# A change to a kernel

A Trainium2 kernel in Tile for eight cores. Each change is traced through the code before it is run; then its result is given, and at the end why.

## The inputs

From the reference program:

~~~python
kernel_name = 'mk_sandwich_d1_jaxref_r8_477394'
~~~

The reference program's inputs, by name, type and shape, before any split over the cores:

~~~text
L0_attn_x: bfloat16 [1, 2048, 256]
L0_attn_w_qkv: bfloat16 [256, 768]
L0_attn_w_o: bfloat16 [256, 256]
L0_ffn_ln_w: bfloat16 [256]
L0_ffn_ff_ln_w: bfloat16 [256]
L0_ffn_wq: bfloat16 [256, 2048]
L0_ffn_wk: bfloat16 [256, 512]
L0_ffn_wv: bfloat16 [256, 512]
L0_ffn_wo: bfloat16 [2048, 256]
L0_ffn_gate_w: bfloat16 [256, 8]
L0_ffn_w1: bfloat16 [8, 256, 896]
L0_ffn_w3: bfloat16 [8, 256, 896]
L0_ffn_w2: bfloat16 [8, 896, 256]
~~~

## The kernel

This version passes the check below.

~~~python
import numpy as np
from contextlib import ExitStack
import concourse.bass as bass
import concourse.tile as tile
from concourse import mybir, masks
FP = mybir.dt.float32
BF = mybir.dt.bfloat16
HF = mybir.dt.float16
I32 = mybir.dt.int32
AF = mybir.ActivationFunctionType
OP = mybir.AluOpType
AX = mybir.AxisListType
GROUPS = [list(range(8))]
L1_SHIFT = -2.0
L1_MEAN, L1_HI = 2.0 ** -12, 1e9
L2_SHIFT = (-20.0, -65.0, -80.0)
L2_LO, L2_HI = 1e-30, 1e35
EPS = 1e-5
PIECES = ((9, 0, 32), (11, 32, 80), (12, 80, 128))
NR = 4
def input_shard_spec():
    return {}
def _tables():
    pos = (8 * np.arange(256)[None, :] + np.arange(8)[:, None]).astype(np.float32)
    inv1 = (1.0 / 10000.0 ** (np.arange(0, 16, 2, dtype=np.float32) / 16)).astype(np.float32)
    f1 = inv1[(np.arange(128) % 16) % 8]
    a1 = (pos[:, None, :] * f1[None, :, None]).astype(np.float32)
    t1 = np.stack([np.cos(a1), np.sin(a1)], axis=2)
    inv2 = (1000000.0 ** (-np.arange(0, 128, 2, dtype=np.float32) / 128)).astype(np.float32)
    f2 = inv2[np.arange(128) % 64]
    a2 = (pos[:, None, :] * f2[None, :, None]).astype(np.float32)
    sg = np.where(np.arange(128) < 64, 1.0, -1.0).astype(np.float32)[None, :, None]
    t2 = np.stack([np.cos(a2), np.sin(a2) * sg], axis=2)
    r = np.arange(128) // 16
    ik = np.arange(128) % 16
    m = np.zeros((8, 128, 4, 16), np.float32)
    for c in range(8):
        iq = np.arange(16)[None, :]
        ok = (ik[:, None] < iq) | ((ik[:, None] == iq) & (r[:, None] <= c))
        m[c] = np.where(ok, 0.0, -60000.0)[:, None, :]
    hm = (np.arange(128)[:, None] // 16 == np.arange(8)[None, :]).astype(np.float32)
    kg = (128 * np.arange(4)[:, None, None] + np.arange(8)[None, :, None] + 8 * np.arange(16)[None, None, :]).reshape(-1)
    kg = np.broadcast_to(kg, (128, 512))
    qg = (8 * (np.arange(128)[None, :, None, None] + 128 * np.arange(2)[None, None, :, None])
          + np.arange(8)[:, None, None, None] - 512 * np.arange(4)[None, None, None, :]).reshape(8, 128, 8)
    c_ = np.ascontiguousarray
    return (c_(t1.reshape(8, 128, 512).astype(np.float32)), c_(t2.reshape(8, 128, 512).astype(np.float16)),
            c_(m.astype(np.float16)), c_(hm), c_(kg.astype(np.float16)), c_(qg.astype(np.float32)))
def kernel(tc, ins, outs):
    nc = tc.nc
    out = outs[0]
    t1, t2, mk, hm, kg, qg = _tables()
    t1d = nc.inline_tensor(t1, name="rope1_tab")
    t2d = nc.inline_tensor(t2, name="rope2_tab")
    mkd = nc.inline_tensor(mk, name="mask_tab")
    hmd = nc.inline_tensor(hm, name="hm_tab")
    kgd = nc.inline_tensor(kg, name="key_tab")
    qgd = nc.inline_tensor(qg, name="query_tab")
    with ExitStack() as st:
        const = st.enter_context(tc.tile_pool(name="const", bufs=1))
        work = st.enter_context(tc.tile_pool(name="work", bufs=2))
        wpool = st.enter_context(tc.tile_pool(name="wts", bufs=NR))
        dram = st.enter_context(tc.tile_pool(name="dram", bufs=1, space=bass.MemoryType.DRAM))
        psA = st.enter_context(tc.tile_pool(name="psA", bufs=1, space=bass.MemoryType.PSUM))
        six = {}
        def banks(*pools):
            if "st" in six:
                six["st"].close()
            six["st"] = ExitStack()
            six["n"] = six.get("n", 0) + 1
            for (k, n) in pools:
                six[k] = six["st"].enter_context(tc.tile_pool(name=f"ps{k}{six['n']}", bufs=n,
                                                              space=bass.MemoryType.PSUM))
        banks(("S", 4), ("G", 2))
        st.callback(lambda: six["st"].close())
        TAG = dict(K1r0="kr", K1r1="kr1", wo2="kr", K1h0="kh0", K2h1="kh0",
                   kgt="kr1", kT21="kT20", v21="v20", qx0="qx0", qx1="qx1", QT1="qx0", wqkv="QT0", wrot="wv2", rt1="wk2")
        def kt_(shape, dt, name):
            return const.tile(shape, dt, name=name, tag=TAG.get(name, name))
        def pS(shape, dt=FP, name="s"):
            return six["S"].tile(shape, dt, name=name, tag="S")
        def pG(shape, dt=FP, name="g"):
            return six["G"].tile(shape, dt, name=name, tag="G")
        def pY(shape, dt=FP, name="y"):
            return psA.tile(shape, dt, name=name, tag="y")
        K1r = [kt_([128, 8, 256], HF, f"K1r{t}") for t in range(2)]
        K2r = [kt_([128, 8, 512], HF, f"K2r{t}") for t in range(2)]
        V1h = [kt_([128, 8, 272], HF, f"V1h{t}") for t in range(2)]
        V2h = [kt_([128, 8, 512], HF, f"V2h{t}") for t in range(2)]
        oall = [dram.tile([128, 8, 256], BF, name="oall0"), kt_([128, 8, 256], BF, "oall1")]
        fgr = const.tile([128, 8, 2], HF, name="fgr")
        opened = ExitStack()
        cc = opened.enter_context(tc.collective(
            replica_groups=GROUPS, sems=13,
            shared_outs=[x[:] for x in K1r + K2r + V1h + V2h + oall + [fgr]]))
        sems = list(cc.sems)
        inc = {}
        def bcast(i, dst, src, pattern):
            inc[i] = cc.remote_dma_broadcast_einops(dst, src, remote_sem=sems[i], repeat=pattern,
                                                     sizes={"k": 8} if "k" in pattern else None)
        def arrive(i, dst):
            cc.wait_inc(sems[i], inc[i], acquire=[dst])
        pid = nc.sync.partition_id()
        xo = kt_([128, 2, 256], BF, "xo")
        xv = ins["L0_attn_x"][0, :, :].rearrange("(t p c) d -> p t (c d)", p=128, c=8)
        nc.sync.dma_start(out=xo[:], in_=xv[:, :, bass.ds(pid * 256, 256)])
        wqkv = kt_([128, 2, 768], BF, "wqkv")
        nc.scalar.dma_start(out=wqkv[:], in_=ins["L0_attn_w_qkv"][:, :].rearrange("(k p) n -> p k n", p=128))
        rt1 = kt_([128, 2, 256], FP, "rt1")
        nc.sync.dma_start(out=rt1[:], in_=t1d[bass.ds(pid, 1), :, :].rearrange("o p (a i) -> p (o a) i", a=2))
        hmt = kt_([128, 8], FP, "hmt")
        nc.scalar.dma_start(out=hmt[:], in_=hmd[:, :])
        parity = kt_([128, 2], FP, "parity")
        nc.vector.tensor_reduce(out=parity[:], in_=hmt[:].rearrange("p (j two) -> p two j", two=2), axis=AX.X, op=OP.add)
        qx = [kt_([128, 2, 8, 128], HF, f"qx{t}") for t in range(2)]
        mask = kt_([128, 4, 16], HF, "mask")
        nc.sync.dma_start(out=mask[:], in_=mkd[bass.ds(pid, 1), :, :, :].rearrange("o p a i -> p (o a) i"))
        qgt = kt_([128, 8], FP, "qgt")
        nc.sync.dma_start(out=qgt[:], in_=qgd[bass.ds(pid, 1), :, :].rearrange("o p a -> p (o a)"))
        ident = kt_([128, 128], HF, "ident")
        masks.make_identity(nc, ident[:])
        identf = kt_([128, 128], FP, "identf")
        masks.make_identity(nc, identf[:])
        ones = kt_([128, 1], BF, "ones")
        nc.vector.memset(ones[:], 1.0)
        epst = kt_([128, 1], FP, "epst")
        nc.vector.memset(epst[:], EPS)
        early = work.tile([128, 1], FP, name="early")
        nc.scalar.activation(early[:], epst[:], AF.Sqrt)
        mhalf = kt_([128, 1], FP, "mhalf")
        nc.gpsimd.memset(mhalf[:], -0.5)
        def bn(src, mv):
            s6 = work.tile([128, 6], FP, name="s6")
            nc.vector.bn_stats(out=s6[:], in_=src)
            return nc.vector.bn_aggr(out=mv, in_=s6[:])
        def rsqrt_act(var_ap, nm):
            t = work.tile([128, 1], FP, name=f"sd_{nm}")
            nc.scalar.activation(t[:], var_ap, AF.Sqrt, bias=epst[:])
            r = work.tile([128, 1], FP, name=f"rs_{nm}")
            nc.vector.reciprocal(r[:], t[:])
            return r
        def rsqrt(var_ap, nm, eps=EPS, both=False):
            r = work.tile([128, 1], FP, name=f"rs_{nm}")
            t = work.tile([128, 1], FP, name="rv")
            nc.vector.tensor_scalar(t[:], var_ap, eps, None, OP.add)
            p = nc.gpsimd.tensor_tensor(r[:], t[:], mhalf[:], OP.pow)
            return (r, p) if both else r
        def transpose2(src, dst, pool, scale=None):
            p = pool([128, 2, 128], HF, "tp")
            for k in range(2):
                nc.tensor.transpose(p[:, k, :], src[:, k * 128:(k + 1) * 128], ident[:])
            if scale is None:
                nc.vector.tensor_copy(dst[:], p[:])
            else:
                for k in range(2):
                    q = nc.vector.tensor_scalar(dst[:, k, :], p[:, k, :], scale[:, k:k + 1], None, OP.mult)
                return q
        wrot = kt_([128, 2, 512], BF, "wrot")
        w4 = wqkv[:, :, 0:512].rearrange("p k (h two j) -> p k h two j", two=2, j=8)
        r4 = wrot[:].rearrange("p k (h two j) -> p k h two j", two=2, j=8)
        for t in range(2):
            nc.gpsimd.memset(qx[t][:].rearrange("p m h q -> p (m h q)"), 0.0)
        xnT, xns = [], []
        behind = None
        for t in range(2):
            mv = work.tile([128, 2], FP, name="mva")
            with ExitStack() as es:
                if behind is not None:
                    es.enter_context(tc.issue_after(behind.ins))
                behind = bn(xo[:, t, :], mv[:])
            r = rsqrt_act(mv[:, 1:2], "a")
            xn = work.tile([128, 256], HF, name="xn")
            nc.vector.tensor_scalar(xn[:], xo[:, t, :], mv[:, 0:1], r[:], OP.subtract, OP.mult)
            xt = kt_([128, 2, 128], HF, f"xnT{t}")
            xns.append((xn, xt))
        nc.scalar.activation(early[:], r[:], AF.Exp, scale=0.0)
        for k in range(2):
            nc.vector.tensor_scalar(r4[:, k, :, 0, :], w4[:, k, :, 1, :], -1.0, None, OP.mult)
            nc.vector.tensor_copy(r4[:, k, :, 1, :], w4[:, k, :, 0, :])
        wu = pG([128, 128], FP, "wu")
        for i in range(32):
            nc.tensor.matmul(wu[:], lhsT=ident[:], rhs=ident[:], start=True, stop=True)
        for (xn, xt) in xns:
            transpose2(xn, xt, pS)
            xnT.append(xt)
        def proj1(t, col0, dst, behind=None, tag=None):
            if tag is None:
                pp = [p([128, 2, 128], FP, "pp") for p in (pS, pG)]
            else:
                pt = psA.tile([128, 2, 2, 128], FP, name="pp", tag=tag)
                pp = [pt[:, i, :, :] for i in range(2)]
            for (i, w) in enumerate((wqkv, wrot)):
                for m in range(2):
                    for k in range(2):
                        nc.tensor.matmul(pp[i][:, m, :], lhsT=w[:, k, col0 + m * 128: col0 + (m + 1) * 128],
                                         rhs=xnT[t][:, k, :], start=(k == 0), stop=(k == 1))
            a = work.tile([128, 2, 128], HF, name="ra1")
            b = work.tile([128, 2, 128], HF, name="rb1")
            ts = slice(t * 128, (t + 1) * 128)
            with ExitStack() as es:
                if behind is not None:
                    es.enter_context(tc.issue_after(behind.ins))
                for (i, o) in enumerate((a, b)):
                    nc.vector.tensor_tensor(o[:], pp[i][:], rt1[:, i:i + 1, ts].to_broadcast([128, 2, 128]), OP.mult)
            return nc.vector.tensor_tensor(dst, a[:], b[:], OP.add)
        qT1 = [kt_([128, 2, 128], HF, f"qT1{t}") for t in range(2)]
        def expand_q(t):
            for j in range(4):
                rows = slice(32 * j, 32 * j + 32)
                for par in range(2):
                    o, i_, m_ = qx[t][rows, :, 2 * j + par, :], qT1[t][rows, :, :], parity[rows, par:par + 1]
                    if j % 2 == 0 or t == 1:
                        q = nc.vector.tensor_scalar(o, i_, m_, None, OP.mult)
                    else:
                        nc.scalar.activation(o, i_, AF.Copy, scale=m_)
            return q
        kT1, vaugs = [], []
        VPAT = "R (k i) f -> S (R i) k f"
        K1h = []
        def load_k1(t):
            K1 = kt_([128, 2, 8, 8, 16], HF, f"K1h{t}")
            K1h.append(K1)
            arrive(t, K1r[t][:])
            for m in range(2):
                c = nc.vector.tensor_copy(K1[:, m, :, :, :].rearrange("p k r i -> p r k i"),
                                          K1r[t][:, :, m * 128:(m + 1) * 128].rearrange("p r (k i) -> p r k i", i=16))
            return c
        for t in range(2):
            vaug = kt_([128, 16, 17], HF, f"vaug{t}")
            nc.vector.memset(vaug[:, :, 16:17], 1.0)
            kT = kt_([128, 256], HF, f"kT1{t}")
            kT1.append(kT)
            c = proj1(t, 256, kT[:].rearrange("p (m i) -> p m i", m=2), hold[0] if t else None, "y" if t else None)
            bcast(t, K1r[t][:], kT[:], "R p f -> S p R f")
            pv = pS([128, 256], FP, "pv")
            for k in range(2):
                nc.tensor.matmul(pv[:], lhsT=xnT[t][:, k, :], rhs=wqkv[:, k, 512:768], start=(k == 0), stop=(k == 1))
            nc.scalar.copy(vaug[:, :, 0:16], pv[:].rearrange("p (h d) -> p h d", d=16))
            vaugs.append(vaug)
            bcast(2 + t, V1h[t][:], vaug[:].rearrange("p h c -> p (h c)"), VPAT)
            if t == 0:
                proj1(t, 0, qT1[t][:], c)
                q0 = expand_q(0)
                with tc.issue_after(q0.ins):
                    hold = [load_k1(0)]
        wu = pG([128, 512], FP, "wu")
        for i in range(5):
            nc.tensor.matmul(wu[:], lhsT=xnT[1][:, 0, :], rhs=wrot[:, 0, :], start=True, stop=True)
        proj1(1, 0, qT1[1][:], c, "acc")
        expand_q(1)
        arrive(2, V1h[0][:])
        load_k1(1)
        arrive(3, V1h[1][:])
        thr = kt_([128, 2], FP, "thr")
        nc.gpsimd.tensor_scalar(thr[:], qgt[:].rearrange("p (t c) -> p t c", c=4)[:, :, 0], 1.0, L1_MEAN, OP.add, OP.mult)
        def wload(d, i):
            tc.add_manual_dep(nc.sync.dma_start(out=d, in_=i).ins, hold[0].ins.name,
                              mybir.DependencyInfo(mybir.DependencyClass.Sync, mybir.DependencyReason.DATA),
                              reason="behind an exchange of keys")
        wo1 = kt_([128, 2, 256], BF, "wo1")
        wload(wo1[:], ins["L0_attn_w_o"][:, :].rearrange("(k p) n -> p k n", p=128))
        rt2 = kt_([128, 2, 256], HF, "rt2")
        wload(rt2[:], t2d[bass.ds(pid, 1), :, :].rearrange("o p (a i) -> p (o a) i", a=2))
        lnw = kt_([128, 2], BF, "lnw")
        ffw = kt_([128, 2], BF, "ffw")
        with nc.allow_non_contiguous_dma(reason="tiny"):
            wload(lnw[:], ins["L0_ffn_ln_w"][:].rearrange("(k p) -> p k", p=128))
            wload(ffw[:], ins["L0_ffn_ff_ln_w"][:].rearrange("(k p) -> p k", p=128))
        wk2 = kt_([128, 2, 512], BF, "wk2")
        wq2 = kt_([128, 2, 2048], BF, "wq2")
        def load_qk2(dst, key, c):
            sg_ = work.tile([128, 2, 512], BF, name="wstage")
            wload(sg_[:], ins[key][:, c * 512:(c + 1) * 512].rearrange("(k p) n -> p k n", p=128))
            for k in range(2):
                nc.gpsimd.tensor_copy(
                    dst[:, k, c * 512:(c + 1) * 512].rearrange("p (h two j) -> p h two j", two=2, j=64),
                    sg_[:, k, :].rearrange("p (h j two) -> p h two j", two=2, j=64))
        load_qk2(wk2, "L0_ffn_wk", 0)
        load_qk2(wq2, "L0_ffn_wq", 0)
        wv2 = kt_([128, 2, 512], BF, "wv2")
        wload(wv2[:], ins["L0_ffn_wv"][:, :].rearrange("(k p) n -> p k n", p=128))
        gw = kt_([128, 2, 8], BF, "gw")
        wload(gw[:], ins["L0_ffn_gate_w"][:, :].rearrange("(k p) n -> p k n", p=128))
        lnf = kt_([128, 2], FP, "lnf")
        nc.vector.tensor_scalar(lnf[:], lnw[:], (1.0 + EPS) ** -0.5, None, OP.mult)
        fff = kt_([128, 2], FP, "fff")
        nc.vector.tensor_copy(fff[:], ffw[:])
        gwf = kt_([128, 2, 8], FP, "gwf")
        nc.vector.tensor_copy(gwf[:], gw[:])
        wo2 = kt_([128, 16, 256], BF, "wo2")
        wload(wo2[:], ins["L0_ffn_wo"][:, :].rearrange("(k p) n -> p k n", p=128))
        W = {}
        def load_expert(e):
            ab = wpool.tile([128, 2, 2, 896], BF, name="w13")
            c = wpool.tile([128, 7, 256], BF, name="w2")
            wload(ab[:, 0, :, :], ins["L0_ffn_w1"][e, :, :].rearrange("(k p) n -> p k n", p=128))
            wload(ab[:, 1, :, :], ins["L0_ffn_w3"][e, :, :].rearrange("(k p) n -> p k n", p=128))
            wload(c[:], ins["L0_ffn_w2"][e, :, :].rearrange("(k p) n -> p k n", p=128))
            W[e] = (ab[:, 0, :, :], ab[:, 1, :, :], c)
        Ss, Ps = {}, {}
        def steps(n, qk, ex, av, ahead=3, lag=1):
            for i in range(min(ahead, n)):
                q = qk(i)
                if i == 0:
                    yield q
            for i in range(n):
                ex(i)
                if i + ahead < n:
                    q = qk(i + ahead)
                if i >= lag:
                    av(i - lag)
                yield q
            for i in range(max(0, n - lag), n):
                av(i)
        def some(g, n):
            for _ in range(n):
                q = next(g)
            return q
        def rest(g):
            for _ in g:
                pass
        def q_lo(t, kt):
            return max(0, 16 * kt - 128 * t)
        NP = 16
        Pbig = [kt_([128, 8, 128], HF, f"P{i}") for i in range(NP // 2)]
        Pring = [Pbig[i // 2][:, 4 * (i % 2):4 * (i % 2) + 4, :] for i in range(NP)]
        zeros = [0] * NP
        pc = [0]
        def new_p(q0, zero_on=None):
            i = pc[0] % NP
            pc[0] += 1
            if zero_on is not None and zeros[i] < q0:
                zero_on.memset(Pring[i][:, :, zeros[i]:q0], 0.0)
                zeros[i] = q0
            zeros[i] = min(zeros[i], q0)
            return Pring[i][:]
        def new_p2(q0, zero_on):
            i = pc[0] % NP
            pc[0] += 2
            z = min(zeros[i:i + 2])
            if z < q0:
                zero_on.memset(Pbig[i // 2][:, :, z:q0], 0.0)
            zeros[i] = zeros[i + 1] = q0
            return Pbig[i // 2][:]
        def att1(t):
            O = []
            chunks = [(kt, m) for kt in range(8 * (t + 1)) for m in range(2)]
            last = 8 * (t + 1) - 1
            def qk(n):
                kt, m = chunks[n]
                q0 = q_lo(t, kt)
                S = pS([128, 8, 128], FP, "S1")
                diag = kt >= 8 * t
                for h0 in (0, 4):
                    q = nc.tensor.matmul(S[:, h0:h0 + 4, q0:128],
                                         lhsT=K1h[kt // 8][:, m, kt % 8, :, :].rearrange("p r i -> p (r i)"),
                                         rhs=qx[t][:, m, h0:h0 + 4, q0:128], start=True, stop=not diag,
                                         skip_group_check=True)
                    if diag:
                        nc.tensor.matmul(S[:, h0:h0 + 4, q0:q0 + 16], lhsT=ident[:], rhs=mask[:], start=False, stop=True,
                                         skip_group_check=True)
                Ss[t, n] = S
                return q
            def ex(n):
                kt, m = chunks[n]
                q0 = q_lo(t, kt)
                P = new_p2(q0, nc.gpsimd if t else nc.vector)
                nc.scalar.activation(P[:, :, q0:128], Ss.pop((t, n))[:, :, q0:128], AF.Exp, scale=0.25, bias=L1_SHIFT)
                Ps[t, n] = P
            def av(n):
                kt, m = chunks[n]
                P = Ps.pop((t, n))
                if n == 0:
                    O.append(psA.tile([128, 16, 17], FP, name="o1", tag="acc"))
                for hh in range(8):
                    h = m * 8 + hh
                    nc.tensor.matmul(O[0][:, h, :], lhsT=P[:, hh, :], rhs=V1h[kt // 8][:, kt % 8, h * 17:(h + 1) * 17],
                                     start=(kt == 0 and h == 0), stop=(kt == last and h == 15), skip_group_check=True)
            return O, steps(len(chunks), qk, ex, av, ahead=3)
        kgt = kt_([128, 512], HF, "kgt")
        def safe_rows(lhsT, kchunk, scale, qg4, av, l_out):
            def scores(c):
                S = pS([128, 512], FP, "Sx")
                nc.tensor.matmul(S[:], lhsT=lhsT, rhs=kchunk(c), start=True, stop=True)
                sm = work.tile([128, 512], FP, name="sm", tag="wstage")
                nc.vector.tensor_scalar(sm[:], kgt[:], qg4[:, c:c + 1], -1e30, OP.is_gt, OP.mult)
                nc.vector.tensor_tensor(sm[:], sm[:], S[:], OP.add)
                return sm
            mx = work.tile([128, 4], FP, name="mx")
            for c in range(4):
                nc.vector.reduce_max(out=mx[:, c:c + 1], in_=scores(c)[:], axis=AX.X)
            nm = work.tile([128, 1], FP, name="nm")
            nc.vector.reduce_max(out=nm[:], in_=mx[:], axis=AX.X)
            nc.vector.tensor_scalar(nm[:], nm[:], -scale, None, OP.mult)
            l4 = work.tile([128, 4], FP, name="l4")
            for c in range(4):
                P = Pring[2 * c][:].rearrange("p h q -> p (h q)")
                nc.scalar.activation(P, scores(c)[:], AF.Exp, scale=scale, bias=nm[:], accum_out=l4[:, c:c + 1])
                pt = pS([128, 4, 128], HF, "ptx")
                for kt in range(4):
                    nc.tensor.transpose(pt[:, kt, :], P[:, kt * 128:(kt + 1) * 128], ident[:])
                PT = Pring[2 * c + 1][:]
                nc.vector.tensor_copy(PT, pt[:])
                for kt in range(4):
                    av(c * 4 + kt, PT[:, kt, :])
            nc.vector.reduce_sum(out=l_out, in_=l4[:], axis=AX.X)
        banks(("S", 3))
        O1, a0 = att1(0)
        some(a0, 1 + 14)
        O1b, a1 = att1(1)
        next(a1)
        rest(a0)
        x1 = kt_([128, 2, 256], FP, "x1")
        xp = kt_([128, 2, 256], FP, "xp")
        mvc = kt_([128, 2, 2], FP, "mvc")
        off = kt_([128, 2], FP, "off")
        rr = kt_([128, 2], FP, "rr")
        okl = kt_([128, 2, 32], FP, "okl")
        K2h = [None, None]
        QT = [None, None]
        hTs = [None, None]
        def init_rr(t, behind):
            with tc.issue_after(behind.ins):
                vc = work.tile([128, 1], FP, name="v2_")
                nc.gpsimd.tensor_scalar(vc[:], mvc[:, t, 1:2], EPS, None, OP.add)
                return nc.gpsimd.tensor_tensor(rr[:, t:t + 1], vc[:], mhalf[:], OP.pow)
        def init_xp(t, behind):
            with tc.issue_after(behind.ins):
                nc.vector.tensor_scalar(xp[:, t, :], x1[:, t, :], mvc[:, t, 0:1], rr[:, t:t + 1], OP.subtract, OP.mult)
            nc.gpsimd.tensor_scalar(x1[:, t, :], x1[:, t, :], off[:, t:t + 1], None, OP.subtract)
        def rope4(dst, w, h0, hT, t, on_act, pool):
            p = pool([128, 4, 128], FP, "pq")
            for j in range(4):
                for k in range(2):
                    nc.tensor.matmul(p[:, j, :], lhsT=w[:, k, (h0 + j) * 128:(h0 + j + 1) * 128], rhs=hT[:, k, :],
                                     start=(k == 0), stop=(k == 1))
            src = p
            if on_act:
                src = work.tile([128, 4, 128], HF, name="rp")
                nc.scalar.copy(src[:], p[:])
            a = work.tile([128, 4, 128], HF, name="ra")
            b = work.tile([128, 4, 128], HF, name="rb")
            ts = slice(t * 128, (t + 1) * 128)
            nc.vector.tensor_tensor(a[:], src[:], rt2[:, 0:1, ts].to_broadcast([128, 4, 128]), OP.mult)
            for (lo, hi) in ((0, 64), (64, 0)):
                nc.vector.tensor_tensor(b[lo:lo + 64, :, :], src[hi:hi + 64, :, :],
                                        rt2[hi:hi + 64, 1:2, ts].to_broadcast([64, 4, 128]), OP.mult)
            return nc.vector.tensor_tensor(dst, a[:], b[:], OP.add)
        def chain(t, O, on_act, pool, safe=None):
            if safe is not None:
                at = safe
            else:
                l = O[:, :, 16]
                rl = work.tile([128, 16], FP, name="rl1")
                nc.vector.reciprocal(rl[:], l)
                at = work.tile([128, 256], HF, name="at")
                nc.vector.tensor_tensor(at[:].rearrange("p (h d) -> p h d", d=16), O[:, :, 0:16],
                                        rl[:].unsqueeze(2).to_broadcast([128, 16, 16]), OP.mult)
                ge = work.tile([128, 16], FP, name="ge1")
                nc.vector.tensor_scalar(ge[:], l, thr[:, t:t + 1], None, OP.is_ge)
                nc.vector.scalar_tensor_tensor(okl[:, t, 16:32], l, L1_HI, ge[:], OP.is_le, OP.mult)
            atT = work.tile([128, 2, 128], HF, name="atT")
            transpose2(at, atT, pool)
            po = pool([128, 256], FP, "po")
            for k in range(2):
                nc.tensor.matmul(po[:], lhsT=atT[:, k, :], rhs=wo1[:, k, :], start=(k == 0), stop=(k == 1))
            mvb = work.tile([128, 2], FP, name="mvb")
            bn(po[:], mvb[:])
            r = rsqrt(mvb[:, 1:2], "b")
            nc.vector.scalar_tensor_tensor(x1[:, t, :], po[:], r[:], xo[:, t, :], OP.mult, OP.add)
            nc.gpsimd.tensor_tensor(off[:, t:t + 1], mvb[:, 0:1], r[:], OP.mult)
            bn(x1[:, t, :], mvc[:, t, :])
            r2, pw2 = rsqrt(mvc[:, t, 1:2], "c", EPS * EPS / (1.0 + EPS), True)
            hold[1:] = [init_rr(t, pw2)]
            hb = work.tile([128, 256], HF, name="hb")
            nc.vector.tensor_scalar(hb[:], x1[:, t, :], mvc[:, t, 0:1], r2[:], OP.subtract, OP.mult)
            yield
            hT = kt_([128, 2, 128], HF, f"hT{t}")
            transpose2(hb, hT, pool, scale=lnf)
            yield
            kT2 = kt_([128, 4, 128], HF, f"kT2{t}")
            last = rope4(kT2[:], wk2, 0, hT, t, on_act, pool)
            if safe is None:
                bcast(4 + t, K2r[t][:], kT2[:].rearrange("p g i -> p (g i)"), "R p f -> S p R f")
            pv2 = pool([128, 512], FP, "pv2")
            for k in range(2):
                nc.tensor.matmul(pv2[:], lhsT=hT[:, k, :], rhs=wv2[:, k, :], start=(k == 0), stop=(k == 1))
            v2 = kt_([128, 512], HF, f"v2{t}")
            if on_act:
                nc.scalar.copy(v2[:], pv2[:])
            else:
                nc.vector.tensor_copy(v2[:], pv2[:])
            if safe is None:
                bcast(6 + t, V2h[t][:], v2[:], VPAT)
            else:
                safe_kv2(t, kT2, v2)
            init_xp(t, last)
            QT[t] = kt_([128, 16, 128], HF, f"QT{t}")
            hTs[t] = hT
        def rope_q(t, g, on_act, pool):
            return rope4(QT[t][:, 4 * g:4 * g + 4, :], wq2, 4 * g, hTs[t], t, on_act, pool)
        def load_kv2(t):
            K2 = kt_([128, 4, 8, 8, 16], HF, f"K2h{t}")
            arrive(4 + t, K2r[t][:])
            K2h[t] = K2
            hold[0] = order_k2(t, range(2), nc.vector)
            arrive(6 + t, V2h[t][:])
        def order_k2(t, gs, eng):
            for g in gs:
                c = eng.tensor_copy(K2h[t][:, g, :, :, :].rearrange("p k r i -> p r k i"),
                                    K2r[t][:, :, g * 128:(g + 1) * 128].rearrange("p r (k i) -> p r k i", i=16))
            return c
        scale2 = 1.0 / float(np.sqrt(128.0))
        def wo_add(t, g, OT, rl):
            for j in range(2):
                pw = (pS if t else pG)([128, 2, 256], FP, "pw")
                for h in range(2):
                    nc.tensor.matmul(pw[:, h, :], lhsT=OT[:, 2 * j + h, :], rhs=wo2[:, 4 * g + 2 * j + h, :],
                                     start=True, stop=True)
                for h in range(2):
                    nc.vector.scalar_tensor_tensor(xp[:, t, :], pw[:, h, :], rl[:, 2 * j + h:2 * j + h + 1],
                                                   xp[:, t, :], OP.mult, OP.add)
        def att2(t):
            nk = 8 * (t + 1)
            pool_kt = (2, 4, 7, 9, 12)
            acc, O2, Ss, Ps = {}, {}, {}, {}
            pc[0] += -pc[0] % 8
            def qk(n):
                g, kt = divmod(n, nk)
                q0 = q_lo(t, kt)
                S = pS([128, 4, 128], FP, "S2")
                diag = kt >= 8 * t
                q = nc.tensor.matmul(S[:, :, q0:128],
                                     lhsT=K2h[kt // 8][:, g, kt % 8, :, :].rearrange("p r i -> p (r i)"),
                                     rhs=QT[t][:, 4 * g:4 * g + 4, q0:128], start=True, stop=not diag,
                                     skip_group_check=True)
                if diag:
                    nc.tensor.matmul(S[:, :, q0:q0 + 16], lhsT=ident[:], rhs=mask[:], start=False, stop=True,
                                     skip_group_check=True)
                Ss[n] = S
                return q
            def ex(n):
                g, kt = divmod(n, nk)
                q0 = q_lo(t, kt)
                P = new_p(q0, None if t else nc.gpsimd).bitcast(BF)
                S = Ss.pop(n)
                cuts = [(0, 16, 0), (16, 128, 1)] if t == 0 and kt == 0 else [(q0, 128, t + 1)]
                for (a0, a1, i) in cuts:
                    nc.scalar.activation(P[:, :, a0:a1], S[:, :, a0:a1], AF.Exp, scale=scale2, bias=L2_SHIFT[i])
                Ps[n] = P
                if t == 0:
                    a = acc.setdefault(g, [])
                    if g in (0, 3) or kt < 3:
                        a.append(P)
                    elif kt == 3:
                        p2, a[2] = a[2], work.tile([128, 4, 128], BF, name="aP")
                        nc.gpsimd.memset(a[2][:, :, 0:32], 0.0)
                        nc.gpsimd.tensor_copy(a[2][:, :, 32:48], p2[:, :, 32:48])
                        nc.gpsimd.tensor_tensor(a[2][:, :, 48:128], p2[:, :, 48:128], P[:, :, 48:128], OP.add)
                    else:
                        nc.gpsimd.tensor_tensor(a[2][:, :, q0:128], a[2][:, :, q0:128], P[:, :, q0:128], OP.add)
                    return
                if kt == 0:
                    acc[g] = [work.tile([128, 4, 128], BF, name="aL", tag="wstage"), None, P]
                a = acc[g]
                if kt == 1:
                    nc.vector.tensor_tensor(a[0][:, :, q0:128], a[2][:, :, q0:128], P[:, :, q0:128], OP.add)
                    if q0:
                        nc.vector.tensor_copy(a[0][:, :, 0:q0], a[2][:, :, 0:q0])
                elif kt in pool_kt:
                    if kt == pool_kt[0]:
                        a[2] = P
                    elif kt == pool_kt[1]:
                        a[1] = work.tile([128, 4, 128], BF, name="aP")
                        qp = q_lo(t, pool_kt[0])
                        if qp:
                            nc.gpsimd.memset(a[1][:, :, 0:qp], 0.0)
                            nc.gpsimd.tensor_copy(a[1][:, :, qp:q0], a[2][:, :, qp:q0])
                        nc.gpsimd.tensor_tensor(a[1][:, :, q0:128], a[2][:, :, q0:128], P[:, :, q0:128], OP.add)
                    else:
                        nc.gpsimd.tensor_tensor(a[1][:, :, q0:128], a[1][:, :, q0:128], P[:, :, q0:128], OP.add)
                elif kt > 1:
                    nc.vector.tensor_tensor(a[0][:, :, q0:128], a[0][:, :, q0:128], P[:, :, q0:128], OP.add)
            def av(n):
                g, kt = divmod(n, nk)
                q0 = q_lo(t, kt)
                if kt == 0:
                    O2[g] = psA.tile([128, 4, 128], FP, name="o2", tag=("y", "acc")[g % 2])
                P = Ps.pop(n)
                nc.tensor.matmul(O2[g][:, :, q0:128], lhsT=V2h[kt // 8][:, kt % 8, g * 128:(g + 1) * 128],
                                 rhs=P[:, :, q0:128], start=(kt == 0), stop=(kt == nk - 1), skip_group_check=True)
                if kt == 2 and g:
                    finish(g - 1)
                elif n == 4 * nk - 1:
                    finish(g)
            def finish(g):
                OT = work.tile([128, 4, 128], BF, name="OT")
                nc.scalar.copy(OT[:], O2[g][:])
                pl = pS([128, 4], FP, "pl")[:]
                for h in range(4):
                    parts = acc[g] if t == 0 else acc[g][:2]
                    for (i, a) in enumerate(parts):
                        nc.tensor.matmul(pl[:, h:h + 1], lhsT=a[:, h, :], rhs=ones[:], start=(i == 0),
                                         stop=(i == len(parts) - 1))
                rl = work.tile([128, 4], FP, name="rl2")
                nc.vector.reciprocal(rl[:], pl)
                ge = work.tile([128, 4], FP, name="ge")
                nc.vector.tensor_scalar(ge[:], pl, L2_LO, None, OP.is_ge)
                nc.vector.scalar_tensor_tensor(okl[:, t, 4 * g:4 * g + 4], pl, L2_HI, ge[:], OP.is_le, OP.mult)
                wo_add(t, g, OT, rl)
            return steps(4 * nk, qk, ex, av)
        htb = kt_([128, 2, 2, 128], BF, "htb")
        we = kt_([128, 2, 8], FP, "we")
        weh = kt_([128, 2, 8], FP, "weh")
        def route(t, pool):
            mve = work.tile([128, 2], FP, name="mve")
            bn(xp[:, t, :], mve[:])
            ms = work.tile([128, 1], FP, name="ms2")
            nc.vector.scalar_tensor_tensor(ms[:], mve[:, 0:1], mve[:, 0:1], mve[:, 1:2], OP.mult, OP.add)
            r, pw = rsqrt(ms[:], "e", EPS, True)
            yield pw
            hn = work.tile([128, 256], FP, name="hn", bufs=1)
            nc.vector.tensor_scalar(hn[:], xp[:, t, :], r[:], None, OP.mult)
            p = pool([128, 2, 128], FP, "tpf")
            for k in range(2):
                nc.tensor.transpose(p[:, k, :], hn[:, k * 128:(k + 1) * 128], identf[:])
            htf = work.tile([128, 2, 128], FP, name="htf", bufs=1)
            for k in range(2):
                nc.scalar.activation(htb[:, k, t, :], p[:, k, :], AF.Copy, scale=fff[:, k:k + 1])
                nc.vector.tensor_scalar(htf[:, k, :], p[:, k, :], fff[:, k:k + 1], None, OP.mult)
            yield
            pg = pool([128, 8], FP, "pg")
            for k in range(2):
                nc.tensor.matmul(pg[:], lhsT=htf[:, k, :], rhs=gwf[:, k, :], start=(k == 0), stop=(k == 1))
            lg = work.tile([128, 8], FP, name="lg")
            nc.vector.tensor_copy(lg[:], pg[:])
            top = work.tile([128, 8], FP, name="top")
            nc.vector.max(out=top[:], in_=lg[:])
            th = work.tile([128, 1], FP, name="th")
            nc.vector.tensor_tensor(th[:], top[:, 0:1], top[:, 1:2], OP.subtract)
            nc.scalar.activation(th[:], th[:], AF.Tanh, scale=0.5)
            g2 = work.tile([128, 1], FP, name="g2")
            nc.vector.tensor_scalar(g2[:], th[:], -0.5, 0.5, OP.mult, OP.add)
            s1 = work.tile([128, 8], FP, name="s1")
            nc.vector.tensor_scalar(s1[:], lg[:], top[:, 0:1], th[:], OP.is_ge, OP.mult)
            s2 = work.tile([128, 8], FP, name="s2")
            nc.vector.tensor_scalar(s2[:], lg[:], top[:, 1:2], g2[:], OP.is_ge, OP.mult)
            nc.vector.tensor_tensor(we[:, t, :], s1[:], s2[:], OP.add)
            nc.vector.tensor_scalar(weh[:, t, :], we[:, t, :], 0.5, None, OP.mult)
        turn = [0]
        held = []
        def moe(*a):
            rest(moe_steps(*a))
        def moe_steps(items, pool, ahead, silu, nxt, left=None):
            fch = [(e, ts, f0, min(2 // len(ts), 7 - f0)) for (e, ts) in items for f0 in range(0, 7, 2 // len(ts))]
            Y = {}
            held[:], late0 = [], held[:]
            late = [(3, add) for (_, add) in late0]
            def gu(n):
                e, ts, f0, nf = fch[n]
                p = pool([128, 2, 256], FP, "gu")
                w = 128 * len(ts)
                for a in range(2):
                    for f in range(nf):
                        for k in range(2):
                            q = nc.tensor.matmul(p[:, a, f * w:(f + 1) * w],
                                             lhsT=W[e][a][:, k, (f0 + f) * 128:(f0 + f + 1) * 128],
                                             rhs=htb[:, k, ts[0]:ts[-1] + 1, :].rearrange("p t q -> p (t q)"),
                                             start=(k == 0), stop=(k == 1))
                Ss[n] = p
                return q
            def act(n):
                e, ts, f0, nf = fch[n]
                p = Ss.pop(n)
                w = 128 * len(ts) * nf
                sg = work.tile([128, 256], BF, name="sg" if silu else "sgt", bufs=3 if silu else 2)
                if silu:
                    nc.scalar.activation(sg[:, 0:w], p[:, 0, 0:w], AF.Silu)
                else:
                    th = work.tile([128, 256], FP, name="tg", tag="rp", bufs=2)
                    nc.scalar.activation(th[:, 0:w], p[:, 0, 0:w], AF.Tanh, scale=0.5)
                    nc.vector.scalar_tensor_tensor(sg[:, 0:w], th[:, 0:w], 1.0, p[:, 0, 0:w], OP.add, OP.mult)
                ac = work.tile([128, 256], BF, name="ac", bufs=3)
                nc.vector.tensor_tensor(ac[:, 0:w], p[:, 1, 0:w], sg[:, 0:w], OP.mult)
                Ps[n] = ac
                if late and n >= late[0][0]:
                    late.pop(0)[1]()
            def down(n):
                e, ts, f0, nf = fch[n]
                ac = Ps.pop(n)
                for (i, t) in enumerate(ts):
                    if f0 == 0:
                        Y[e, t] = psA.tile([128, 256], FP, name="ye", tag=("y", "acc")[(i + turn[0]) % 2])
                    for f in range(nf):
                        c = (f * len(ts) + i) * 128
                        nc.tensor.matmul(Y[e, t][:], lhsT=ac[:, c:c + 128], rhs=W[e][2][:, f0 + f, :],
                                         start=(f0 + f == 0), stop=(f0 + f == 6))
                    if f0 + nf == 7:
                        turn[0] += 1
                        def add(e=e, t=t):
                            nc.vector.scalar_tensor_tensor(xp[:, t, :], Y[e, t][:], (we if silu else weh)[:, t, e:e + 1],
                                                           xp[:, t, :], OP.mult, OP.add)
                        late.append((n + 4, add))
                if f0 + nf == 7:
                    nxt(e)
            yield from steps(len(fch), gu, act, down, ahead=ahead)
            if left is None:
                for (_, add) in late:
                    add()
            else:
                left += late
        ob = kt_([128, 2, 256], BF, "ob")
        def final_ln(t):
            mvf = work.tile([128, 2], FP, name="mvf")
            bn(xp[:, t, :], mvf[:])
            r = rsqrt_act(mvf[:, 1:2], "f") if t else rsqrt(mvf[:, 1:2], "f")
            yf = work.tile([128, 256], FP, name="yf", tag="rp")
            nc.vector.tensor_scalar(yf[:], xp[:, t, :], mvf[:, 0:1], None, OP.subtract)
            nc.vector.scalar_tensor_tensor(ob[:, t, :], yf[:], r[:], x1[:, t, :], OP.mult, OP.add)
        ch = chain(0, O1[0], False, pY)
        next(ch)
        for c in range(1, 4):
            with tc.issue_after(hold[1].ins):
                load_qk2(wq2, "L0_ffn_wq", c)
        with tc.issue_after(some(a1, 7).ins):
            next(ch)
        with tc.issue_after(some(a1, 1).ins):
            rest(ch)
        for g in range(4):
            rope_q(0, g, False, pY)
        some(a1, 22)
        load_kv2(0)
        order_k2(0, range(2, 4), nc.vector)
        a2 = att2(0)
        next(a2)
        rest(a1)
        banks(("S", 4), ("G", 2))
        ch = chain(1, O1b[0], True, pG)
        next(ch)
        with tc.issue_after(some(a2, 14).ins):
            next(ch)
        with tc.issue_after(some(a2, 2).ins):
            rest(ch)
        load_kv2(1)
        for e in range(NR):
            load_expert(e)
        rope_q(1, 0, True, pG)
        rest(a2)
        ro = route(0, pG)
        with tc.issue_after(next(ro).ins):
            order_k2(1, range(2, 4), nc.gpsimd)
        a2 = att2(1)
        some(a2, 7)
        with tc.issue_after(hold[0].ins):
            q1 = rope_q(1, 1, True, pG)
        with tc.issue_after(some(a2, 11).ins), tc.issue_after(q1.ins):
            next(ro)
        with tc.issue_after(some(a2, 4).ins):
            rest(ro)
        some(a2, 3)
        rope_q(1, 2, True, pG)
        some(a2, 16)
        rope_q(1, 3, True, pG)
        rest(a2)
        def load_next(e):
            if e + NR < 8:
                load_expert(e + NR)
        def keep(e):
            pass
        moe([(0, (0,))], pG, 2, False, keep, held)
        ro = route(1, pG)
        next(ro)
        mo = moe_steps([(e, (0,)) for e in range(1, 4)], pS, 3, True, keep)
        with tc.issue_after(some(mo, 8).ins):
            next(ro)
        with tc.issue_after(some(mo, 2).ins):
            rest(ro)
        rest(mo)
        okm = work.tile([128, 1], FP, name="okm")
        nc.vector.tensor_reduce(out=okm[:], in_=okl[:].rearrange("p t h -> p (t h)"), axis=AX.X, op=OP.min)
        fg = kt_([128, 2], HF, "fg")
        nc.vector.tensor_copy(fg[:], okm[:].to_broadcast([128, 2]))
        bcast(10, fgr[:], fg[:], "R p f -> S p R f")
        moe([(e, (1,)) for e in range(4)], pS, 3, True, load_next)
        moe([(e, (0, 1)) for e in range(4, 5)] + [(e, (0,)) for e in range(5, 8)], pS, 3, True, keep)
        final_ln(0)
        bcast(8, oall[0][:], ob[:, 0, :], "R p f -> S p R f")
        def store(t, eng):
            eng.dma_start(out=out[0, t * 1024:(t + 1) * 1024, :].rearrange("(p c) d -> p c d", c=8), in_=oall[t][:])
        arrive(8, oall[0][:])
        store(0, nc.sync)
        moe([(e, (1,)) for e in range(5, 8)], pS, 3, True, keep)
        final_ln(1)
        for (i, p0, p1) in PIECES:
            bcast(i, oall[1][p0:p1], ob[p0:p1, 1, :], "R p f -> S p R f")
        arrive(10, fgr[:])
        okb = work.tile([128, 1], BF, name="okb")
        nc.vector.tensor_reduce(out=okb[:], in_=fgr[:].rearrange("p r f -> p (r f)"), axis=AX.X, op=OP.min)
        pk = pG([1, 1], FP, "pk")
        nc.tensor.matmul(pk[:], lhsT=okb[:], rhs=ones[:], start=True, stop=True)
        ok = kt_([1, 1], I32, "ok")
        nc.vector.tensor_scalar(ok[:], pk[:], 127.5, None, OP.is_ge)
        for (i, p0, p1) in PIECES:
            arrive(i, oall[1][p0:p1])
            nc.sync.dma_start(out=out[0, 1024 + 8 * p0:1024 + 8 * p1, :].rearrange("(p c) d -> p c d", c=8),
                              in_=oall[1][p0:p1])
        opened.close()
        def gather(dst, src, pattern="R p f -> S p R f"):
            with tc.collective(replica_groups=GROUPS, sems=1, shared_outs=[dst]) as c:
                n = c.remote_dma_broadcast_einops(dst, src, remote_sem=c.sems[0], repeat=pattern,
                                                   sizes={"k": 8} if "k" in pattern else None)
                c.wait_inc(c.sems[0], n, acquire=[dst])
        kall = dram.tile([128, 8, 512], HF, name="kall")
        kall1 = dram.tile([128, 8, 256], HF, name="kall1")
        def safe_kv2(t, kT2, v2):
            gather(kall[:], kT2[:].rearrange("p g i -> p (g i)"))
            gather(V2h[t][:], v2[:], VPAT)
            K2 = kt_([128, 4, 8, 8, 16], HF, f"K2h{t}")
            for g in range(4):
                for kt in range(8):
                    c0 = g * 128 + kt * 16
                    nc.sync.dma_start(out=K2[:, g, kt, :, :], in_=kall[:, :, c0:c0 + 16])
            K2h[t] = K2
        okv = nc.values_load(ok[0:1, 0:1], min_val=0, max_val=1)
        with tc.If(okv < 1):
            nc.sync.dma_start(out=kgt[:], in_=kgd[:, :])
            K1h = []
            for t in range(2):
                gather(kall1[:], kT1[t][:])
                gather(V1h[t][:], vaugs[t][:].rearrange("p h c -> p (h c)"), VPAT)
                K1 = kt_([128, 2, 8, 8, 16], HF, f"K1h{t}")
                for m in range(2):
                    for kt in range(8):
                        c0 = m * 128 + kt * 16
                        nc.sync.dma_start(out=K1[:, m, kt, :, :], in_=kall1[:, :, c0:c0 + 16])
                K1h.append(K1)
            ats = []
            for t in range(2):
                q = const.tile([128, 2, 8, 128], HF, name="qxs", tag="qx0")
                for m in range(2):
                    for h in range(8):
                        nc.vector.tensor_scalar(q[:, m, h, :], qT1[t][:, m, :], hmt[:, h:h + 1], None, OP.mult)
                at = work.tile([128, 256], HF, name="at")
                with tc.For_i(0, 2) as m, tc.For_i(0, 8) as h8:
                    v1x = work.tile([128, 16, 16], HF, name="v1x", bufs=1)
                    k1x = const.tile([128, 2048], HF, name="k1x", tag="QT0")
                    for hf in range(2):
                        nc.vector.tensor_copy(v1x[:, hf * 8:(hf + 1) * 8, :],
                                              V1h[hf][:, :, bass.ds(h8 * 17 + m * 136, 16)])
                        nc.vector.tensor_copy(k1x[:, hf * 1024:(hf + 1) * 1024],
                                              K1h[hf][:].rearrange("p m k r i -> p (m k r i)")[:, bass.ds(m * 1024, 1024)])
                    ob_ = psA.tile([128, 16], FP, name="osx", tag="y")
                    q1 = work.tile([128, 128], HF, name="q1x", bufs=1)
                    nc.vector.tensor_copy(q1[:], q[:].rearrange("p m h q -> p (m h q)")[:, bass.ds(m * 1024 + h8 * 128, 128)])
                    def avx(kt, PT, ob_=ob_):
                        nc.tensor.matmul(ob_[:], lhsT=PT, rhs=v1x[:, kt, :], start=(kt == 0), stop=(kt == 15))
                    lx = work.tile([128, 1], FP, name="lx")
                    safe_rows(q1[:], lambda c: k1x[:, c * 512:(c + 1) * 512], 0.25, qgt[:, 4 * t:4 * t + 4], avx, lx[:])
                    nc.vector.reciprocal(lx[:], lx[:])
                    nc.vector.tensor_scalar(at[:, bass.ds(m * 128 + h8 * 16, 16)], ob_[:], lx[:], None, OP.mult)
                ats.append(at)
            for t in range(2):
                rest(chain(t, None, False, pG, ats[t]))
                for g in range(4):
                    rope_q(t, g, False, pG)
            for t in range(2):
                for g in range(4):
                    lx = work.tile([128, 4], FP, name="lx2")
                    OT = work.tile([128, 4, 128], BF, name="OT")
                    for j in range(4):
                        ob_ = psA.tile([128, 128], FP, name="osx", tag="y")
                        def avx(kt, PT, ob_=ob_, g=g):
                            nc.tensor.matmul(ob_[:], lhsT=V2h[kt // 8][:, kt % 8, g * 128:(g + 1) * 128], rhs=PT,
                                             start=(kt == 0), stop=(kt == 15))
                        def kch(c, g=g):
                            return K2h[c // 2][:, g, :, :, :].rearrange("p k r i -> p (k r i)")[
                                :, (c % 2) * 512:(c % 2 + 1) * 512]
                        safe_rows(QT[t][:, 4 * g + j, :], kch, scale2, qgt[:, 4 * t:4 * t + 4], avx, lx[:, j:j + 1])
                        nc.vector.tensor_copy(OT[:, j, :], ob_[:])
                    rl = work.tile([128, 4], FP, name="rl2")
                    nc.vector.reciprocal(rl[:], lx[:])
                    wo_add(t, g, OT, rl)
                rest(route(t, pS))
            for e in range(NR):
                load_expert(e)
            moe([(e, (0, 1)) for e in range(8)], pS, 3, True, load_next)
            for t in range(2):
                final_ln(t)
                gather(oall[t][:], ob[:, t, :])
                store(t, nc.sync)
~~~

## The check

Each version is built for the chip and then run in the instruction-level simulator with its race detector on. The run must end, and the outputs must be finite and agree with the reference within bounds. A version can fail by a data race, a semaphore race, a deadlock, NaN or inf, wrong values, a read of memory that it has not written, or a refusal by the build. The simulator fills memory that was never written with NaN and refuses most reads of bytes that still belong to an earlier tile. Tile gives a tile its slot at its first write; tiles of one tag take their slots in the order in which the code first writes them, while other ready work may be reordered; a deadlock over slots is found when the kernel is built. The race detector takes semaphore waits and drains, with what follows from them, as order. Queue order serves between TensorE's matmuls and transposes, except in the row-tile case below; on another engine it does not order a compute instruction's write after an earlier compute instruction's read, whatever the distance. It also counts as data races, when nothing orders them, two engines on one PSUM bank and 32-partition quadrant, reads included; two matmuls from different row tiles of one tiling mode into one bank and quadrant; and two Pool instructions in which different Q7 cores both read or both write the same 16 partitions, the cores being counted from each operand's start partition. A wait on an engine's compute instruction covers its earlier compute instructions. Most reads of SBUF or PSUM bytes last written under another tensor's name are refused, padding included.

## Change 1, to the kernel above

~~~diff
--- before.py
+++ after.py
@@ -16,6 +16,7 @@
 L2_SHIFT = (-20.0, -65.0, -80.0)
 L2_LO, L2_HI = 1e-30, 1e35
 EPS = 1e-5
+LATE0 = 0
 PIECES = ((9, 0, 32), (11, 32, 80), (12, 80, 128))
 NR = 4
 def input_shard_spec():
@@ -511,15 +512,21 @@
                                     K2r[t][:, :, g * 128:(g + 1) * 128].rearrange("p r (k i) -> p r k i", i=16))
             return c
         scale2 = 1.0 / float(np.sqrt(128.0))
-        def wo_add(t, g, OT, rl):
+        held = []
+        def wo_add(t, g, OT, rl, leave=False):
             for j in range(2):
                 pw = (pS if t else pG)([128, 2, 256], FP, "pw")
                 for h in range(2):
                     nc.tensor.matmul(pw[:, h, :], lhsT=OT[:, 2 * j + h, :], rhs=wo2[:, 4 * g + 2 * j + h, :],
                                      start=True, stop=True)
                 for h in range(2):
-                    nc.vector.scalar_tensor_tensor(xp[:, t, :], pw[:, h, :], rl[:, 2 * j + h:2 * j + h + 1],
-                                                   xp[:, t, :], OP.mult, OP.add)
+                    def add(j=j, h=h, pw=pw):
+                        nc.vector.scalar_tensor_tensor(xp[:, t, :], pw[:, h, :], rl[:, 2 * j + h:2 * j + h + 1],
+                                                       xp[:, t, :], OP.mult, OP.add)
+                    if leave and j:
+                        held.append((0, add))
+                    else:
+                        add()
         def att2(t):
             nk = 8 * (t + 1)
             pool_kt = (2, 4, 7, 9, 12)
@@ -607,7 +614,7 @@
                 ge = work.tile([128, 4], FP, name="ge")
                 nc.vector.tensor_scalar(ge[:], pl, L2_LO, None, OP.is_ge)
                 nc.vector.scalar_tensor_tensor(okl[:, t, 4 * g:4 * g + 4], pl, L2_HI, ge[:], OP.is_le, OP.mult)
-                wo_add(t, g, OT, rl)
+                wo_add(t, g, OT, rl, t == 1 and g == 3)
             return steps(4 * nk, qk, ex, av)
         htb = kt_([128, 2, 2, 128], BF, "htb")
         we = kt_([128, 2, 8], FP, "we")
@@ -648,14 +655,15 @@
             nc.vector.tensor_tensor(we[:, t, :], s1[:], s2[:], OP.add)
             nc.vector.tensor_scalar(weh[:, t, :], we[:, t, :], 0.5, None, OP.mult)
         turn = [0]
-        held = []
         def moe(*a):
             rest(moe_steps(*a))
         def moe_steps(items, pool, ahead, silu, nxt, left=None):
             fch = [(e, ts, f0, min(2 // len(ts), 7 - f0)) for (e, ts) in items for f0 in range(0, 7, 2 // len(ts))]
             Y = {}
-            held[:], late0 = [], held[:]
-            late = [(3, add) for (_, add) in late0]
+            late0 = []
+            if left is None:
+                held[:], late0 = [], held[:]
+            late = [(LATE0 + i, add) for (i, (_, add)) in enumerate(late0)]
             def gu(n):
                 e, ts, f0, nf = fch[n]
                 p = pool([128, 2, 256], FP, "gu")
@@ -681,10 +689,11 @@
                     nc.scalar.activation(th[:, 0:w], p[:, 0, 0:w], AF.Tanh, scale=0.5)
                     nc.vector.scalar_tensor_tensor(sg[:, 0:w], th[:, 0:w], 1.0, p[:, 0, 0:w], OP.add, OP.mult)
                 ac = work.tile([128, 256], BF, name="ac", bufs=3)
-                nc.vector.tensor_tensor(ac[:, 0:w], p[:, 1, 0:w], sg[:, 0:w], OP.mult)
+                c = nc.vector.tensor_tensor(ac[:, 0:w], p[:, 1, 0:w], sg[:, 0:w], OP.mult)
                 Ps[n] = ac
                 if late and n >= late[0][0]:
-                    late.pop(0)[1]()
+                    with tc.issue_after(c.ins):
+                        late.pop(0)[1]()
             def down(n):
                 e, ts, f0, nf = fch[n]
                 ac = Ps.pop(n)
@@ -768,10 +777,11 @@
         def keep(e):
             pass
         moe([(0, (0,))], pG, 2, False, keep, held)
+        mo = moe_steps([(e, (0,)) for e in range(1, 4)], pS, 3, True, keep)
+        some(mo, 1 + LATE0 + 3)
         ro = route(1, pG)
         next(ro)
-        mo = moe_steps([(e, (0,)) for e in range(1, 4)], pS, 3, True, keep)
-        with tc.issue_after(some(mo, 8).ins):
+        with tc.issue_after(some(mo, 4 - LATE0).ins):
             next(ro)
         with tc.issue_after(some(mo, 2).ins):
             rest(ro)
~~~

### Trace

1. The hunks, in order.
 - `LATE0 = 0` is a new module constant.
 - `held = []` moves above `wo_add`, which gains `leave`. With it, the two `j == 1` additions into `xp[:, 1, :]` become closures in `held`. They read `pw` (PSUM tag "S") and `rl` (work tag "rl2").
 - `finish` passes `t == 1 and g == 3` as `leave`.
 - `moe_steps` drains `held` only when `left is None`, and the late thresholds become 0, 1, 2.
 - `act` keeps the product instruction as `c` and wraps the late addition in `tc.issue_after(c.ins)`.
 - The driver advances `mo` by `1 + LATE0 + 3` before `route(1, pG)`, then by `4 - LATE0`.

2. Names and closures. Is every value bound when a postponed `add` finally runs? `j`, `h` and `pw` are default arguments. `t` and `rl` belong to that one call of `wo_add`, which nothing rebinds. `held` is created before `att2(0)` is driven. The `c` in `act` is local, and `down` has its own `c`. All bindings hold.

3. Contents of `held`. `rest(a2)` runs `finish(3)` at n = 63. There `j = 0` adds at once, and `j = 1` appends two entries. Next comes `moe([(0, (0,))], pG, 2, False, keep, held)`. Here `left` is not None, so `late0 = []` and `held` keeps its two entries. The chunks are f0 = 0, 2, 4, 6 with nf = 2, 2, 2, 1. `down(3)` reaches `f0 + nf == 7` and appends expert 0's addition as (7, add). No later `act` exists there, so `left += late` extends the same list in place. `held` then has three entries: two for `xp[:, 1, :]`, then expert 0's for `xp[:, 0, :]`. Could the local rebinding lose them? An in-place list extension keeps the identity, so none is lost.

4. The drain. The body of `mo` starts at its first `next`, with `left` None, and takes the three entries as late = (0, 1, 2). It has 12 chunks. Calls to `next`:
 - first: `gu(0)`, yield;
 - second: `gu(1)`, `gu(2)`, `act(0)`, `gu(3)`, yield;
 - third: `act(1)`, `gu(4)`, `down(0)`, yield;
 - fourth: `act(2)`, `gu(5)`, `down(1)`, yield.
 `some(mo, 4)` makes exactly these, and each `act` pops one entry. Both additions into `xp[:, 1, :]` are therefore traced by `act(1)`, before `route(1, pG)` reads `bn(xp[:, 1, :], mve[:])`. Could route see a partial sum? It follows both in the code, so the tracked read after write covers it.

5. Other readers of `xp[:, 1, :]` between `finish(3)` and the drain. The expert 0 block reads `htb`, which holds t = 0 data at that point, and its addition touches `xp[:, 0, :]`. `ro` for t = 0 was exhausted before. No reader falls in the gap.

6. The "S" slots. The pool has 4 banks, and a `pw` of [128, 2, 256] fp32 is 2048 bytes, one bank. The last tiles of that tag are `pl`, `pw0`, `pw1`; the expert 0 block and `route` use "G". Then come `gu0`, `gu1`, `gu2`, which fill the three banks other than `pw1`'s. `gu3` is written in the code before the `act(1)` addition that last reads `pw1`. Can `gu3` and that addition wait for each other? `gu3` needs one free bank. `gu0`'s bank is free after `act(0)`, and the addition releasing `pw1` needs only `c` of `act(1)`, hence `gu1`. Neither path needs `gu3` or any later write of the tag, so even a strict rotation through `pw1`'s bank progresses.

7. Overwriting `pw1` before it is read. Does `gu3` being written earlier in the code endanger the late read? The slot is given at the first write and only after the release, which depends on all accessors of `pw1`, the postponed addition among them. The same situation stands in `att2`: at `finish(g - 1)` the score tiles i+1 to i+3 await their reads while `pl`, `pw0`, `pw1` are written. Six tiles share four banks there, and the release rule is what governs.

8. PSUM collisions. The Trainium skill's PSUM page makes two engines on one bank and quadrant at once an error. While `pw1` lives, its bank sees only the two finished matmuls and the VectorE reads, which wait for them. Expert 0's `Y` has turn 0, tag "y". Expert 1's `Y` takes "acc" in `down(0)`, and expert 2 takes "y" again only at `down(4)`, after the third addition in `act(2)`. `O2[3]` in "acc" was already read by the copy into `OT`. No overlap remains.

9. `rl` and the scale. "rl2" has two slots, and `finish(3)` of t = 1 writes the last one on the normal path; the next "rl2" is inside the `tc.If`. The bytes are intact at the drain. Expert 0's closure carries its own `silu` = False, so it uses `weh`, complete since `rest(ro)` for t = 0.

10. `issue_after(c.ins)`. The edge goes from each VectorE addition to a VectorE product traced just before it. Can it close a cycle? The products depend on `gu`, the Silu, and `htb` for t = 0, none of which reads `xp` after the postponed additions. The edge only points backwards.

11. Generator counts. `some(mo, 4)`, `some(mo, 4)`, `some(mo, 2)` make 10 of 13 yields, so no StopIteration. The first two sum to 8, the earlier count. `route(1)` uses "G" and its own work tags, apart from `sg` and `ac`. Its write of `htb[:, k, 1, :]` is disjoint from the t = 0 rows `mo` reads. Later `moe` calls find `held` empty, the safe path included, where `leave` stays False.

12. Operands are unchanged: each addition has one PSUM tensor, an SBUF [128, 1] scalar and SBUF `xp`, legal for VectorE. Rounding order of the sums is unchanged for each row block. The riskiest new access is the `act(1)` read of `pw1` after `gu3` is written in the code; the release on all accessors closes it, and step 6 excludes a cycle. The forecast is a pass.

Verdict before the run: it passes the check (chance of passing: 93 in 100).

### Result

The version deadlocked.

~~~text
concourse.bass_interp.DeadlockException: Deadlock detected!
Tile ac_2910 (needed by I-2911, InstTensorTensor from kernel.py::692) is waiting for a slot of tag 'ac' (without tag= or offset=, a tile's tag is its name) of pool 'work' (bufs=3); all of that tag's slots are held by ac_2868, ac_2879, ac_2895.
Tile ye_2890 (needed by I-2891, InstMatmult from kernel.py::705) is waiting for a slot of tag 'y' of pool 'psA' (bufs=1); all of that tag's slots are held by ye_2795.
Tile gu_2929 (needed by I-2930, InstMatmult from kernel.py::674) is waiting for a slot of tag 'S' of pool 'psS3' (bufs=4); all of that tag's slots are held by gu_2870, gu_2881, gu_2897, gu_2913.
Tile sg_2951 (needed by I-2952, InstActivation from kernel.py::686) is waiting for a slot of tag 'sg' (without tag= or offset=, a tile's tag is its name) of pool 'work' (bufs=3); all of that tag's slots are held by sg_2908, sg_2924, sg_2935.
If the tiles on a line above must be live at the same time, raise bufs= for their tag or give some of them another tag.
Core 0, ins I-2892, InstMatmult from kernel.py::705 deadlocked waiting for instruction I-2891, InstMatmult from kernel.py::705 to start in instruction I-2892
Core 0, ins I-2906, InstMatmult from kernel.py::705 deadlocked waiting for instruction I-2892, InstMatmult from kernel.py::705 to start in instruction I-2906
Core 0, ins I-2912, InstTensorScalarPtr from kernel.py::710 deadlocked waiting for instruction I-2911, InstTensorTensor from kernel.py::692 to start in instruction I-2912
Core 0, ins I-2927, InstTensorTensor from kernel.py::692 deadlocked waiting for instruction I-2911, InstTensorTensor from kernel.py::692 to start in instruction I-2927
Core 0, ins I-2928, InstTensorScalarPtr from kernel.py::710 deadlocked waiting for instruction I-2927, InstTensorTensor from kernel.py::692 to start in instruction I-2928
[cut]
~~~

## Trying a fix

Step 10 checked `issue_after(c.ins)` only for the carried additions, but it ties every late addition popped in `act`. The numbers fit the block that opens with `(4, (0, 1))`: `down(6)` queues two additions at 10; I-2912 and I-2928 are those of `act(10)` and `act(11)`. `ye_2795` is expert 4's t = 0 tile: eight earlier turns give tag "y". `down(7)`, expert 5's first (I-2891), needs "y" again and waits for I-2912. The new edge puts I-2912 behind product I-2911, whose `ac_2910` is the fourth "ac" after those of `act(7)` to `act(9)`. `ac_2868` is freed only by `down(7)`: a cycle. The safe path's two-row blocks repeat it. The repair tried here leaves a block's own additions free of the product and keeps the edge for the carried ones, so it belongs at the pop.

~~~diff
--- before.py
+++ after.py
@@ -693,5 +693,9 @@
                 Ps[n] = ac
                 if late and n >= late[0][0]:
-                    with tc.issue_after(c.ins):
+                    if late0:
+                        late0.pop(0)
+                        with tc.issue_after(c.ins):
+                            late.pop(0)[1]()
+                    else:
                         late.pop(0)[1]()
             def down(n):
~~~

`late` starts with exactly the entries of `late0`, so the first three pops of `mo` keep the edge and every later pop is free as in the passing kernel. I-2912 can then run before I-2911 and release `ye_2795`, in the safe path too. The three edges left sit at `act(0)` to `act(2)`, whose "ac" slots need no later `down`. The remaining risk is the held `pw` bank among the score slots or the moved `route(1, pG)`; both look acyclic. Chance of passing: 90 in 100.

The patched version passed the check.

The pass bears out that expert 4's t = 0 addition, queued by `down(6)`, must be free to run before the product traced just ahead of it; the single-row blocks do not close this cycle. The patched version was not run on a chip. The patch cures the fault for the check: the cycle itself is gone. It gives up the edge on each block's own additions and keeps it on the carried ones. No run tested the other hunks alone, nor the safe path's two-row blocks before the patch.

## Why change 1 failed

The deciding rule comes from the code: an ordering edge added to slot release in two tags, "y" and "ac". The addition that frees a "y" tile may not be placed behind a product whose own slot frees only after that tile does.

Before the change the addition was also written after the product, but it needed no matmul later than those of `down(6)` and could be issued ahead of product 10. That freedom protected the passing kernel.

On a chip. The build stops while the instructions are being ordered, so no program exists and nothing reaches a chip.

The trace in hindsight. Step 10 went wrong in taking "The edge only points backwards." as proof that no cycle closes. It tested the edge against data dependencies, `gu`, Silu, `htb` and `xp`, and never asked which slot the product needs or which slot the addition releases.

Step 11 says rightly that "Later `moe` calls find `held` empty", but those calls are changed all the same, because `late.append((n + 4, add))` feeds the same pop. Steps 6 and 8 checked "S" and the first drain block; there `act(2)` releases "y" before `down(4)`, which is right.

Working through the block with expert 4 by hand would have shown it: additions at 10 and 11, the next "y" tile in `down(7)`, and `bufs=3` for `ac`. Step 12 named the read of `pw1` as the riskiest access and leaned on step 6 to exclude a cycle, which step 6 did for that read alone. The counts in steps 3, 4 and 11 hold.

To carry over. When an ordering edge is put on an instruction that releases a slot, check every caller's loop shape: the instruction it must follow may itself need a slot that frees only after that release, in another tag as here or in the same one.
